# A change to a kernel

A Trainium2 kernel in Tile. Each change is traced through the code before it is run; then its result is given, and at the end why.

## The inputs

From the reference program:

~~~python
kernel_name = 'mk_adaln_ffn_d2_seqx_r8_5d5998'
~~~

The reference program's inputs, by name, type and shape:

~~~text
x: float32 [64, 32, 512]
itok_B_8_3872: int32 [64]
itok_B_2_6: int32 [64]
L0_cond_log_dt: float32 [32]
L0_cond_C: float32 [32, 64, 2]
L0_cond_log_A_real: float32 [32, 64]
L0_cond_A_imag: float32 [32, 64]
L0_cond_D: float32 [32]
L0_ffn_weight: float32 [512, 512]
L0_ffn_lora_A: float32 [8, 512, 16]
L0_ffn_lora_B: float32 [8, 16, 512]
L0_ffn_gw1: float32 [32, 512]
L0_ffn_gb1: float32 [32]
L0_ffn_ln_gamma: float32 [32]
L0_ffn_ln_beta: float32 [32]
L0_ffn_gw2: float32 [8, 32]
L0_ffn_gb2: float32 [8]
L1_cond_W_gate: float32 [1376, 512]
L1_cond_W_up: float32 [1376, 512]
L1_cond_W_down: float32 [512, 1376]
L1_cond_A_gate: float32 [1, 16, 16, 512]
L1_cond_B_gate: float32 [1, 16, 1376, 16]
L1_cond_A_up: float32 [1, 16, 16, 512]
L1_cond_B_up: float32 [1, 16, 1376, 16]
L1_cond_A_down: float32 [1, 16, 16, 1376]
L1_cond_B_down: float32 [1, 16, 512, 16]
L1_ffn_gate_w: float32 [16, 512]
L1_ffn_w_gate_up: float32 [16, 256, 512]
L1_ffn_w_down: float32 [16, 512, 128]
L1_ffn_shared_w_gate_up: float32 [1024, 512]
L1_ffn_shared_w_down: float32 [512, 512]
~~~

## The kernel

This version passes the check below. Parts that the changes do not touch are left out, as marked.

~~~python
from contextlib import ExitStack
import numpy as np
import concourse.bass as bass
import concourse.tile as tile
from concourse import mybir
from concourse._compat import with_exitstack
F32 = mybir.dt.float32
I32 = mybir.dt.int32
AF = mybir.ActivationFunctionType
ALU = mybir.AluOpType
AX = mybir.AxisListType
PSUM = bass.MemoryType.PSUM
DRAM = bass.MemoryType.DRAM
P = 128
B, H, L = 64, 32, 512
NS = 64
TB, NTB = 512, 4
HB = TB // B
NC = L // P
NT = B * H // P
E0, R0, G0 = 8, 16, 32
CAP = int(3.0 * B * H / E0)
F, NF = 1376, 11
E1 = 16
QC = P // 4
NS1 = 4
NTE = 47
NTU = 42
NA, NB = 16, 32
NQ = NA + NB
KW = 640
SLOT = 1536
GB = 8
NG, TG = B // GB, GB * H
HG = GB // 2
RK = 16
TW = HG * RK // 2
DW = L // 2 + 2 * TW
FP = NF * P
BW = L // 2
NJ = (NF + 1) // 2
NQ_A = NC + NJ
AW = 2 * RK * NQ_A
TWO_PI_HI = 6.28125
TWO_PI_LO = 2.0 * np.pi - 6.28125
LN2_HI = 0.693145751953125
LN2_LO = np.log(2.0) - 0.693145751953125
MAGIC = 12582912.0
EDGE = 3.1415925
C_ID, C_ONE, C_POS, C_L, C_R = 0, 128, 256, 304, 308
C_SGN, C_B1, C_B2, C_IOTA = 310, 311, 315, 319
C_OWN = 335
C_HALF = 339
NCONST = 355
D_UP, D_COL, D_TOK = 0, 128, 256
NDISP = 272
# ... lines 57 to 70 left out
    for at, phase in ((C_B1, p < NS), (C_B2, p >= NS)):
# ... lines 72 to 85 left out
def kernel_body(ctx: ExitStack, tc: tile.TileContext, a: dict, out: bass.AP):
    nc = tc.nc
    mm, tt, ts = nc.tensor.matmul, nc.vector.tensor_tensor, nc.vector.tensor_scalar
    stt, red = nc.vector.scalar_tensor_tensor, nc.vector.tensor_reduce
    const = ctx.enter_context(tc.tile_pool(name="const", bufs=1))
    keep = ctx.enter_context(tc.tile_pool(name="keep", bufs=1, side="right"))
    dram = ctx.enter_context(tc.tile_pool(name="dram", bufs=1, space=DRAM))
    ps_mm = ctx.enter_context(tc.tile_pool(name="ps_mm", bufs=2, space=PSUM))
    ps_td = ctx.enter_context(tc.tile_pool(name="ps_td", bufs=2, space=PSUM))
    ps_acc = ctx.enter_context(tc.tile_pool(name="ps_acc", bufs=4, space=PSUM))
    def bank(pool, name):
        return pool.tile([P, TB], F32, tag="bank", name=name)
    def over(x, n):
        return x.unsqueeze(2).to_broadcast([x.shape[0], x.shape[1], n])
    def rows(x, n):
        return x.unsqueeze(1).to_broadcast([x.shape[0], n, x.shape[1]])
    first = ExitStack()
    wl0 = first.enter_context(tc.tile_pool(name="wl0", bufs=1))
    cst = const.tile([P, NCONST], F32, name="cst")
    s4 = wl0.tile([P, 5, H], F32, name="s4")
    nc.sync.dma_start(s4, a["s4"])
    nc.sync.dma_start(cst, a["cst"])
    dsk = wl0.tile([1, H], F32, name="dsk")
    nc.gpsimd.dma_start(dsk, a["dskip"])
    ints = wl0.tile([P, 2, B], I32, name="ints")
    nc.gpsimd.dma_start(ints[:, 0, :], a["length"].partition_broadcast(P))
    nc.gpsimd.dma_start(ints[:, 1, :], a["lora_idx"].partition_broadcast(P))
    row0 = wl0.tile([P, 3 * G0 + E0], F32, name="row0")
    nc.gpsimd.dma_start(row0, a["row0"].partition_broadcast(P))
    gw2 = wl0.tile([G0, E0], F32, name="gw2")
    nc.gpsimd.dma_start(gw2, a["gw2"])
    ag = wl0.tile([P, NC, G0 + P], F32, name="ag")
    nc.gpsimd.dma_start(ag, a["ag"])
    gw = const.tile([P, NC, QC], F32, name="gw")
    nc.gpsimd.dma_start(gw, a["gw"])
    ident = cst[:, C_ID : C_ID + P]
    ones = cst[:, C_ONE : C_ONE + P]
    def col(i):
        return cst[:, i : i + 1]
    def top2(v, oh, best, low, pool):
        t, n = v.shape[1], v.shape[2]
        iota = rows(cst[:, C_IOTA : C_IOTA + n], t)
        at = pool.tile([P, t], F32, tag="top_at", name="top_at")
        cand = pool.tile([P, t, n], F32, tag="top_cand", name="top_cand")
        rest = pool.tile([P, t, n], F32, tag="top_rest", name="top_rest")
# ... lines 131 to 140 left out
    xall = keep.tile([P, NC, H, B], F32, name="xall")
# ... lines 142 to 144 left out
    w0 = wl0.tile([P, NC + 1, L], F32, name="w0")
    nc.sync.dma_start(w0, a["w0"])
    kpad = dram.tile([H, KW], F32, name="kpad")
    intf = wl0.tile([P, 2, B], F32, name="intf")
    mlen = wl0.tile([P, NC, B], F32, name="mlen")
# ... lines 150 to 153 left out
    wcond = cond.enter_context(tc.tile_pool(name="wcond", bufs=1, side="right"))
    lora = cond.enter_context(tc.tile_pool(name="lora", bufs=2, side="right"))
    stream = cond.enter_context(tc.tile_pool(name="stream", bufs=4, side="right"))
    sums_d = dram.tile([NF, P, 4 * BW], F32, name="sums_d")
    shared_d = dram.tile([P, 3 * BW], F32, name="shared_d")
    blocks = {}
    def fetch(n):
        g, j = divmod(n, NF)
        blocks[n] = stream.tile([P, 7 * BW], F32, tag="w", name=f"w_{n}")
        if g == 0:
            nc.sync.dma_start(blocks[n][:, 0 : 4 * BW], a["cw"][j])
        else:
            nc.sync.dma_start(blocks[n][:, 0 : 3 * BW], a["cw"][j][:, 0 : 3 * BW])
            nc.sync.dma_start(blocks[n][:, 3 * BW :], sums_d[j])
    def block(n, i):
        return blocks[n][:, i * BW : (i + 1) * BW]
    def combine(n):
        a11, a12, a22, a21, s2, s3, s4 = (block(n, i) for i in range(7))
        tt(s3, a11, a21, ALU.subtract)
        tt(a21, a21, a22, ALU.add)
        tt(s2, a21, a11, ALU.subtract)
        tt(s4, a12, s2, ALU.subtract)
        (nc.gpsimd if n < 2 else nc.sync).dma_start(sums_d[n], blocks[n][:, 3 * BW :])
    wn = wcond.tile([P, NF, 2, DW], F32, name="wn")
    room = [
        [lora.tile([P, 2 * FP], F32, tag="wb", name="kgen"), 2 * FP],
        [lora.tile([P, 2, NC, P], F32, tag="wr", name="kgen_more", bufs=1).rearrange("p k c t -> p (k c t)"), NC * 2 * P],
    ]
    def small(n=H):
        part = next(r for r in room if r[1] >= n)
        part[1] -= n
        return part[0][:, part[1] : part[1] + n]
    def by_head(n, k):
        return small(n * k).rearrange("p (n k) -> p n k", k=k)
    zero = small(P - 1)[:H]
    nc.gpsimd.memset(zero, 0.0)
    nc.gpsimd.dma_start(kpad[:, 0 : P - 1], zero)
    def run(*streams):
        while streams:
            streams = [x for x in streams if next(x, run) is not run]
    def exp_parts(x, n):
# ... lines 195 to 205 left out
        return m, s.bitcast(F32)
    def sine(o, theta, k, at):
        if at is None:
            yield ts(k, theta, 1.0 / (2 * np.pi), MAGIC, ALU.mult, ALU.add)
            yield ts(k, k, MAGIC, None, ALU.subtract)
        else:
            yield ts(k, theta, 1.0 / (2 * np.pi), col(at + 1), ALU.mult, ALU.add)
            yield ts(k, k, MAGIC, MAGIC, ALU.add, ALU.subtract)
        yield stt(o, k, -TWO_PI_HI, theta, ALU.mult, ALU.add)
        yield stt(o, k, -TWO_PI_LO, o, ALU.mult, ALU.add)
        if at is None:
            yield ts(o, o, -EDGE, EDGE, ALU.max, ALU.min)
            nc.scalar.activation(o, o, AF.Sin)
        else:
            yield ts(o, o, col(at + 2), col(at + 3), ALU.max, ALU.min)
            nc.scalar.activation(o, o, AF.Sin, bias=col(at))
    a_im, c_both = s4[:, 2, :], s4[:, 3:5, :]
    start = small(1)
# ... lines 224 to 226 left out
    def exponential(o, x):
        m, s = yield from exp_parts(x, H)
        yield stt(o, m, 1.0, s, ALU.add, ALU.mult)
    run(exponential(dt, s4[:, 0, :]), exponential(a_re, s4[:, 1, :]))
    im, nre = small(), small()
    tt(im, a_im, dt, ALU.mult)
    stt(nre, a_re, -1.0, dt, ALU.mult, ALU.mult)
    pos = cst[:, C_POS : C_POS + NQ]
    dec, th, kk, sn1 = (by_head(HB, NQ) for _ in range(4))
    kk2, sn2 = by_head(HB, NA), by_head(HB, NA)
    th3, k3, sn3 = (by_head(2, H) for _ in range(3))
    ksb = by_head(HB, NB)
    p_re, q_im = small(), small()
    class Kernels:
        def __init__(self, q):
            self.q, self.hs = q, slice(q * HB, (q + 1) * HB)
        def decays(self):
            tt(dec, over(nre[:, self.hs], NQ), rows(pos, HB), ALU.mult)
            nc.scalar.activation(dec, dec, AF.Exp)
        def angles(self):
            yield tt(th, over(im[:, self.hs], NQ), rows(pos, HB), ALU.mult)
            yield from sine(sn1, th, kk, C_B1)
        def more_angles(self):
            yield from sine(sn2, th[:, :, 0:NA], kk2, C_B2)
        def weighed(self):
            hs, self.wk = self.hs, kk2
            yield tt(sn1[:, :, NA:NQ], sn1[:, :, NA:NQ], dec[:, :, NA:NQ], ALU.mult)
            yield tt(self.wk, sn1[:, :, 0:NA], over(p_re[:, hs], NA), ALU.mult)
            yield tt(sn2, sn2, over(q_im[:, hs], NA), ALU.mult)
            yield tt(self.wk, self.wk, sn2, ALU.add)
            yield tt(self.wk, self.wk, dec[:, :, 0:NA], ALU.mult)
        def products(self):
            self.kp = bank(ps_td, f"kp_{self.q}")
            for i in range(HB):
                mm(self.kp[:NA, i * NB : (i + 1) * NB], self.wk[:, i, :], sn1[:, i, NA:NQ], start=True, stop=True)
        def to_memory(self):
            hs = self.hs
            nc.vector.tensor_copy(ksb[:NA], self.kp[:NA, 0 : HB * NB].rearrange("a (h b) -> a h b", b=NB))
            tt(ksb[0:1, :, 0], ksb[0:1, :, 0], dsk[:, hs], ALU.add)
            to = kpad[hs, P - 1 : P - 1 + L].rearrange("h (a b) -> a h b", b=NB)
            nc.scalar.dma_start(to, ksb[:NA])
        def steps(self):
            yield self.decays()
            yield from self.angles()
            yield from self.more_angles()
            yield from self.weighed()
    early = Kernels(0)
    rden, t0, t1 = small(), small(), small()
    def angles():
        yield early.decays()
        yield nc.vector.tensor_copy(th3[:, 0, :], im)
        yield ts(th3[:, 1, :], im, 0.5, None, ALU.mult)
        yield from sine(sn3, th3, k3, None)
        yield from early.angles()
        yield from early.more_angles()
        yield tt(t0, a_re, a_re, ALU.mult)
        yield tt(t1, a_im, a_im, ALU.mult)
        yield tt(t0, t0, t1, ALU.add)
        yield nc.vector.reciprocal(rden, t0)
        yield ts(rden, rden, 2.0, None, ALU.mult)
    def product(out, x, re, im, sign=1):
        yield tt(by_re, x, rows(re, 2), ALU.mult)
        yield tt(by_im, x, rows(im, 2), ALU.mult)
        parts = by_re[:, 0, :], by_im[:, 1, :]
        yield tt(out[0], *parts[::sign], ALU.subtract)
        yield tt(out[1], by_re[:, 1, :], by_im[:, 0, :], ALU.add)
    v, by_re, by_im = (by_head(2, H) for _ in range(3))
    def coefficients():
        m, s = yield from exp_parts(nre, H)
        e1, cm1, n_re, n_im, w0, w1 = (small() for _ in range(6))
        yield tt(e1, m, s, ALU.mult)
# ... lines 298 to 301 left out
        yield tt(n_re, n_re, cm1, ALU.add)
        yield from product((v[:, 0, :], v[:, 1, :]), c_both, n_re, n_im)
        yield from product((w0, w1), v, a_re, a_im, -1)
        yield stt(p_re, w0, col(C_SGN), rden, ALU.mult, ALU.mult)
        yield tt(q_im, w1, rden, ALU.mult)
    run(angles(), coefficients())
    run(early.weighed())
    early.products()
    nc.vector.tensor_copy(intf, ints)
    early.to_memory()
    for _ in range(5):
        mm(bank(ps_mm, "unread"), ident, xT[0][:, 0, :], start=True, stop=True)
    for j in range(NC):
        ts(mlen[:, j, :], intf[:, 0, :], col(C_L + j), None, ALU.is_gt)
    row_a, row_b = const.tile([P, B], I32, name="row_a"), const.tile([P, 3, NG], I32, name="row_b")
    own = wl0.tile([P, 3, NG], I32, name="own")
    rows_f = wl0.tile([P, B + 3 * NG], F32, name="rows_f")
    nc.gpsimd.dma_start(own, a["lora_own"])
    def table_rows():
        ts(rows_f[:, 0:B], intf[:, 1, :], float(P), col(C_L), ALU.mult, ALU.add)
        nc.vector.tensor_copy(row_a, rows_f[:, 0:B])
        nc.vector.tensor_copy(rows_f[:, B:], own.rearrange("p k g -> p (k g)"))
        up, down = rows_f[:, B : B + 2 * NG], rows_f[:, B + 2 * NG :]
        ts(up, up, float(RK), col(C_R), ALU.mult, ALU.add)
        ts(down, down, float(RK), col(C_R + 1), ALU.mult, ALU.add)
        nc.vector.tensor_copy(row_b.rearrange("p k g -> p (k g)"), rows_f[:, B:])
    class Adapters:
        def __init__(self, g):
            self.g, self.step = g, 0
            self.wa = lora.tile([P, GB, AW], F32, tag="wa", name=f"wa_{g}", bufs=1)
            self.wb = lora.tile([P, 2 * FP], F32, tag="wb", name=f"wb_{g}")
            self.wd = lora.tile([P, L], F32, tag="wd", name=f"wd_{g}")
        def rows(self, n):
            g = self.g
            for i in range(self.step, min(self.step + n, GB + 3)):
                if i < GB:
                    at = bass.IndirectOffsetOnAxis(ap=row_a[:, g * GB + i : g * GB + i + 1], axis=0)
                    to, src = self.wa[:, i, :], a["la"]
                else:
                    k = i - GB
                    at = bass.IndirectOffsetOnAxis(ap=row_b[:, k, g : g + 1], axis=0)
                    to, src = self.wd, a["ld"]
                    if k < 2:
                        to, src = self.wb[:, k * FP : (k + 1) * FP], a["lb"]
                nc.vector.memset(to[:, 0:1], 0.0)
                nc.gpsimd.indirect_dma_start(to, None, src, at)
            self.step += n
        def all(self):
            return self.wa.rearrange("p b (i q) -> p b i q", q=NQ_A), self.wb, self.wd
    def columns(g, j):
        lo = j // NJ * RK
        src = got[g][0][:, :, lo : lo + RK, NC + j % NJ].rearrange("p (h s b) r -> p s h b r", h=2, s=2)
        for half in range(2):
            at = half * (TW + L // 2)
            to = wn[:, j, :, at : at + TW].rearrange("p s (b r) -> p s b r", r=RK)
            nc.vector.tensor_copy(to, src[:, :, half])
    def gathered_down(g):
        wr = lora.tile([P, 2, NC, P], F32, tag="wr", name=f"wr_{g}", bufs=1)
        for half in range(2):
            to = wr[:, half].rearrange("p c (k b r) -> p k c b r", k=2, b=HG)
            for k in range(2):
                src = got[g][0][:, half * HG : (half + 1) * HG, k * RK : (k + 1) * RK, 0:NC]
                nc.scalar.copy(to[:, k], src.rearrange("p b r c -> p c b r"))
        return wr
    x1d = dram.tile([NTB, P, NC, TB], F32, name="x1d")
    yd = dram.tile([NTE * P, L], F32, name="yd")
    with tc.tile_pool(name="l0", bufs=1) as l0, tc.tile_pool(name="l0b", bufs=2) as l0b:
        hg = l0.tile([P, NT, G0], F32, name="hg")
        none = l0.tile([P, P], F32, name="none")
        tmp = [l0.tile([P, 4, P], F32, name=f"tmp_{tb}") for tb in range(NTB)]
        mu, var, rstd, nw = (l0.tile([P, NT], F32, name=x) for x in ("mu", "var", "rstd", "nw"))
        gates = l0.tile([P, NT, E0], F32, name="gates_sb")
        oh, best = l0.tile([P, 2, NT, E0], F32, name="oh0"), l0.tile([P, 2, NT], F32, name="best0")
        sg = l0.tile([P, 2, NT], F32, name="sg0")
        cn = bank(ps_acc, "counts")
        def convolved(tb, hl, yT):
            h = tb * HB + hl
            if h % 2 == 0:
                g = l0b.tile([P, 2, L], F32, tag="g", name=f"g_{h}", bufs=3)
                for i, n in ((0, 1), (1, 1)) if h == 0 else ((0, 2),):
                    src = kpad.offset + (h + i) * KW
                    src = bass.AP(tensor=kpad.tensor, offset=src, ap=[[1, P], [KW, n], [1, L]])
                    load = nc.sync.dma_start(g[:, i : i + n, :], src)
                if hl == HB - 2 and tb > 0:
                    with tc.issue_after(load.ins):
                        for n in ((0, 1), (2, 3), ())[tb - 1]:
                            fetch(n)
                        for j in range((tb - 1) * 4, min(tb * 4, NF)):
                            nc.sync.dma_start(wn[:, j, :, TW : TW + L // 2], a["cn"][j])
                if h == HB - 2:
                    with tc.issue_after(load.ins):
                        for later in range(1, NTB):
                            nc.sync.dma_start(xT[later], a["xT"][later])
                toeplitz.append(g)
            g = toeplitz[-1]
            y = bank(ps_mm, f"y_{h}")
            cols = slice(hl * B, (hl + 1) * B)
            for d in range(NC):
                mm(
                    y[:, d * B : NC * B],
                    g[:, h % 2, d * P : (d + 1) * P],
                    xT[tb][:, 0 : NC - d, cols],
                    start=(d == 0),
                    stop=(d == NC - 1),
                )
            tt(yT[:, :, cols], y[:, 0 : NC * B].rearrange("p (c b) -> p c b", b=B), mlen, ALU.mult)
            if tb in (1, 2):
                coming[0].rows(1)
        def by_tokens(tb, yT):
            for i in range(4):
                n = tb * 4 + i
                gt = bank(ps_td, f"gt_{n}")
                for c in range(NC):
                    mm(
                        gt[:, 0 : G0 + P],
                        yT[:, c, i * P : (i + 1) * P],
                        ag[:, c, :],
                        start=(c == 0),
                        stop=(c == NC - 1),
                    )
                tt(hg[:, n, :], gt[:, 0:G0], row0[:, 0:G0], ALU.add)
                nc.scalar.copy(tmp[tb][:, i, :], gt[:, G0 : G0 + P])
        def normed(tb):
            ns = slice(tb * 4, tb * 4 + 4)
            h, m, v, r, w = hg[:, ns, :], mu[:, ns], var[:, ns], rstd[:, ns], nw[:, ns]
            sq = l0b.tile([P, 4, G0], F32, tag="sq", name=f"sq_{tb}", bufs=1)
# ... lines 428 to 443 left out
        def turned(tb):
            tr = bank(ps_td, f"hgT_{tb}")
            for i in range(4):
                nc.tensor.transpose(tr[:G0, i * P : (i + 1) * P], hg[:, tb * 4 + i, :], ident)
            hT = l0b.tile([P, TB], F32, tag="tw", name=f"hT_{tb}")
            nc.scalar.copy(hT[:G0], tr[:G0, :])
            return hT
        def gated(tb, hT):
            gp = bank(ps_td, f"gates_{tb}")
            for i in range(4):
                mm(gp[:, i * E0 : (i + 1) * E0], hT[:G0, i * P : (i + 1) * P], gw2, start=True, stop=True)
            return gp
        def chosen(tb, gp):
            ns = slice(tb * 4, tb * 4 + 4)
            to = gates[:, ns, :]
            tt(to, gp[:, 0 : 4 * E0].rearrange("p (n e) -> p n e", e=E0), rows(row0[:, 3 * G0 :], 4), ALU.add)
            run(top2(to, oh[:, :, ns, :], best[:, :, ns], -1e30, l0))
        def counted(tb):
            for n in range(tb * 4, tb * 4 + 4):
                mm(cn[:, 0 : 2 * E0], ones, oh[:, :, n, :], start=(n == 0), stop=(n == NT - 1))
        def main(yT, ps, o, cs=range(NC)):
            for c in cs:
                mm(
                    ps,
                    w0[:, c, o * P : (o + 1) * P],
                    yT[:, c, :],
                    start=(c == 0),
                    stop=(c == NC - 1),
                )
        def added(tb, o, ps):
            tt(xT[tb][:, o, :], xT[tb][:, o, :], ps, ALU.add)
        toeplitz, coming = [], []
        for tb in range(NTB):
            if tb == 1:
                coming.append(Adapters(0))
                got = [coming[0].all()]
            yT = l0b.tile([P, NC, TB], F32, tag="yT", name=f"yT_{tb}")
            later = Kernels(tb + 1) if tb + 1 < NTB else None
            steps = later.steps() if later is not None else iter(())
            for hl in range(HB):
                convolved(tb, hl, yT)
                next(steps, None)
                next(steps, None)
                if hl == 1 and tb > 0:
                    counted(tb - 1)
                if tb == NTB - 1:
                    for j in range(hl, NF, HB):
                        columns(0, j)
            by_tokens(tb, yT)
            run(steps)
            if tb == 2:
                wr = gathered_down(0)
            ps = [bank(ps_acc, f"main_{tb}_{o}") for o in range(2)]
            main(yT, ps[0], 0)
            if later is not None:
                later.products()
            normed(tb)
            if later is not None:
# ... lines 502 to 514 left out
            if tb == NTB - 1:
                nc.scalar.activation(l0.tile([P, 1], F32, name="one_exp"), col(C_SGN), AF.Exp)
# ... lines 517 to 537 left out
        allowed = l0.tile([P, 2, E0], F32, name="allowed")
# ... lines 539 to 548 left out
        wgt = l0.tile([P, NT * E0], F32, name="wgt")
        tt(wgt, oh[:, 0, :, :].rearrange("p n e -> p (n e)"), oh[:, 1, :, :].rearrange("p n e -> p (n e)"), ALU.add)
        def weighed(tb):
            flat = tmp[tb].rearrange("p i (e r) -> p (i e) r", r=R0)
            tt(flat, flat, over(wgt[:, tb * 4 * E0 : (tb + 1) * 4 * E0], R0), ALU.mult)
        def across(tb):
            tr = bank(ps_td, f"tmpT_{tb}")
            for i in range(4):
                nc.tensor.transpose(tr[:, i * P : (i + 1) * P], tmp[tb][:, i, :], ident)
            tw = l0b.tile([P, TB], F32, tag="tw", name=f"tw_{tb}")
            nc.scalar.copy(tw, tr)
            return tw
        def raised(tb, tw):
            for o in range(NC):
                up = bank(ps_acc, f"lora_{tb}_{o}")
                mm(up, w0[:, NC, o * P : (o + 1) * P], tw, start=True, stop=True)
                added(tb, o, up)
            nc.gpsimd.dma_start(x1d[tb], xT[tb])
# ... lines 567 to 571 left out
        for tb in range(NTB):
# ... lines 573 to 578 left out
    zd = dram.tile([NT * P, L], F32, name="zd")
    wshared = ctx.enter_context(tc.tile_pool(name="wshared", bufs=1))
    sw = [wshared.tile([P, SLOT], F32, name=f"sw_{j}") for j in range(NS1)]
    for j in range(NS1):
        nc.sync.dma_start(sw[j], a["sw"][j])
    glu = ctx.enter_context(tc.tile_pool(name="glu", bufs=2))
    rt = ctx.enter_context(tc.tile_pool(name="rt", bufs=1))
    disp = rt.tile([P, NDISP], F32, name="disp")
    nc.gpsimd.dma_start(disp, a["disp"])
    lg = rt.tile([P, NT, E1], F32, name="lg")
    oh = rt.tile([P, 2, NT, E1], F32, name="oh")
    best, shr = rt.tile([P, 2, NT], F32, name="best"), rt.tile([P, 2, NT], F32, name="shr")
    mx, sm = rt.tile([P, NT], F32, name="mx"), rt.tile([P, NT], F32, name="sm")
    both = rt.tile([P, NT, E1], F32, name="both")
    posi = rt.tile([P, 2, NT], I32, name="posi")
    tok = rt.tile([P, NTE + 1], I32, name="tok")
    of_tile = rt.tile([1, NTE + 1], I32, name="of_tile")
    zT = xT
    NE = NT * E1
    def logits(q):
        lp = bank(ps_td, f"lp_{q}")
        for c in range(NC):
            for n in range(NTB):
                mine = xall[:, c, n * HB : (n + 1) * HB, q * 16 : (q + 1) * 16]
                mm(lp[n * QC : (n + 1) * QC, 0:P], gw[:, c, :], mine, start=(c == 0), stop=(c == NC - 1))
        lt = glu.tile([P, TB], F32, tag="si", name=f"lt_{q}")[:, 0:P]
        nc.scalar.copy(lt, lp[:, 0:P])
        return lt
    def by_tokens(q, lt):
        lp = bank(ps_td, f"lpt_{q}")
        nc.tensor.transpose(lp[:, 0:P], lt, ident)
        to = lg[:, q * NTB : (q + 1) * NTB, :]
        nc.vector.tensor_copy(to, lp[:, 0:P].rearrange("p (n e) -> p n e", e=QC)[:, :, 0:E1])
    def chosen(q):
# ... lines 613 to 627 left out
        tt(both[:, ns, :], o[:, 0, :, :], o[:, 1, :, :], ALU.add)
    def gate_up(ps, tb, j, which, cs=range(NC), bs=slice(0, B)):
        to = ps.rearrange("p (h b) -> p h b", b=B)[:, :, bs]
        for c in cs:
            i = which * L + c * P
            mine = xall[:, c, tb * HB : (tb + 1) * HB, bs]
            mm(to, sw[j][:, i : i + P], mine, start=(c == 0), stop=(c == NC - 1))
    halves, differences = [], []
    def differ(g):
        b11, b12, b21, b22 = (xall[:, k : k + 2, :, lo : lo + HG] for k in (0, 2) for lo in (g * GB, g * GB + HG))
        halves.append((b11, b12, b21, b22))
        t = l1.tile([P, 4, 2, P], F32, tag="t", name=f"t_{g}")
        t1, t2, t3, t4 = (t[:, i].rearrange("p c (h b) -> p c h b", b=HG) for i in range(4))
        differences.append([t[:, i] for i in range(4)])
        tt(t1, b12, b11, ALU.subtract)
        tt(t2, b22, t1, ALU.subtract)
        tt(t3, b22, b12, ALU.subtract)
        tt(t4, b21, t2, ALU.subtract)
    def combine_shared(j):
        if j == NS1 - 1:
            ssw.append(l1.tile([P, 4 * BW], F32, tag="t", name="ssw_made"))
        a11, a12, a21, a22 = (sw[j][:, i * BW : (i + 1) * BW] for i in range(4))
        s2, s3, s4 = (ssw[j - 1][:, i * BW : (i + 1) * BW] for i in range(3))
        tt(s3, a11, a21, ALU.subtract)
        tt(a21, a21, a22, ALU.add)
        tt(s2, a21, a11, ALU.subtract)
        tt(s4, a12, s2, ALU.subtract)
        if j == NS1 - 1:
            nc.sync.dma_start(shared_d, ssw[j - 1][:, 0 : 3 * BW])
    def by_blocks(to, n, i, x):
        for c in range(2):
            mm(to, block(n, i)[:, c * P : (c + 1) * P], x[:, c], start=(c == 0), stop=(c == 1))
    def adapted(g, j, r, wb):
        to = l1.tile([P, 4, 4, P], F32, tag="lo", name=f"los_{g}_{j}", bufs=1)
# ... lines 662 to 675 left out
    kept = ctx.enter_context(tc.tile_pool(name="kept", bufs=1))
    ssw = [kept.tile([P, 3 * BW], F32, name=f"ssw_{j}") for j in range(1, NS1 - 1)]
    l1s = ExitStack()
    l1 = l1s.enter_context(tc.tile_pool(name="l1c", bufs=2))
    def batches(g, c, half=None):
        lo, n = (g * GB, GB) if half is None else (g * GB + half * HG, HG)
        return xall[:, c, :, lo : lo + n]
    def ranks(g, wr):
        ps = bank(ps_td, f"r_{g}")
# ... lines 685 to 693 left out
        r = l1.tile([P, 2, P], F32, tag="r", name=f"rs_{g}")
# ... lines 695 to 698 left out
    def features(half):
        return slice(TW, DW - TW) if half == 0 else slice(0, L // 2)
    class Group:
        def __init__(self, g):
            self.g = g
            self.zp = [[bank(ps_acc, f"zp_{g}_{half}_{s}") for s in range(2)] for half in range(2)]
        def down(self, j, at):
            for half in range(2):
                lo = half * TW
                for s in range(2):
                    mm(
                        self.zp[half][s][:, 0 : DW - TW],
                        at[:, 1 - half, :],
                        wn[:, j, s, lo : lo + DW - TW],
                        start=(j == 0),
                        stop=(j == NF - 1),
                    )
        def own(self):
# ... lines 717 to 726 left out
            self.zt = [l1.tile([P, L], F32, tag="zt", name=f"zt_{self.g}_{half}", bufs=3) for half in range(2)]
# ... lines 728 to 731 left out
        def turn_own(self):
            ps = bank(ps_td, f"rdt_{self.g}")
            nc.tensor.transpose(ps[:, 0:P], rdm, ident)
            self.rd = l1.tile([P, P], F32, tag="rd", name=f"rd_{self.g}")
            nc.scalar.copy(self.rd, ps[:, 0:P])
        def adapt(self):
            zls = [bank(ps_td, f"zl_{self.g}_{half}") for half in range(2)]
            for half, zl in enumerate(zls):
                mine = slice(half * P // 2, (half + 1) * P // 2)
                mm(zl, self.rd[mine], got[self.g][2][mine], start=True, stop=True)
            for half, zl in enumerate(zls):
                zt = self.zt[half]
                tt(zt, zt, zl, ALU.add)
                n = self.g * 2 + half
                nc.sync.dma_start(zd[n * P : (n + 1) * P, :], zt)
        def turn(self):
            for half in range(2):
                ps = bank(ps_td, f"ztp_{self.g}_{half}")
                for c in range(NC):
                    nc.tensor.transpose(ps[:, c * P : (c + 1) * P], self.zt[half][:, c * P : (c + 1) * P], ident)
                lo = self.g * GB + half * HG
                copy = (nc.vector.tensor_copy, nc.scalar.copy)[half]
                copy(xall[:, :, :, lo : lo + HG], ps.rearrange("p (c h b) -> p c h b", c=NC, b=HG))
    r = ranks(0, wr)
    differ(0)
    rdm = l1.tile([P, GB * RK], F32, name="rdm", bufs=1)
    past = None
    for g in range(NG):
        wa, wb, wd = got[g]
        this = Group(g)
        before = None
        for j in range(NF):
# ... lines 764 to 776 left out
            gu = l1.tile([P, 4, P], F32, tag="gu", name=f"gus_{g}_{j}")
# ... lines 778 to 793 left out
            si = glu.tile([P, TB], F32, tag="si", name=f"si_{g}_{j}")[:, 0:TG]
            nc.scalar.activation(si, flat[:, 0:TG], AF.Silu)
            at = glu.tile([P, TB], F32, tag="at", name=f"at_{g}_{j}")[:, 0:TG]
# ... lines 797 to 840 left out
    TH = TB // 2
    def quarters(tb):
        return [xT[tb][:, k : k + 2, lo : lo + TH] for k in (0, 2) for lo in (0, TH)]
    def differing(tb, t):
        b11, b12, b21, b22 = quarters(tb)
        yield tt(t[0], b12, b11, ALU.subtract)
        yield tt(t[1], b22, t[0], ALU.subtract)
        yield tt(t[2], b22, b12, ALU.subtract)
        yield tt(t[3], b21, t[1], ALU.subtract)
    def in_place_of(tb):
        return [xT[tb][:, i, :].rearrange("p (c t) -> p c t", c=2) for i in range(4)]
    def seven(tb, j, banks, si, at, done):
        b11, b12, b21, b22 = quarters(tb)
        t1, t2, t3, t4 = diffs[tb]
        gate, up = (x.rearrange("p (k t) -> p k t", k=2) for x in (si, at))
        def products(k, *parts):
            ps = bank(banks[k % len(banks)], f"sgu_{tb}_{j}_{k}").rearrange("p (k t) -> p k t", k=2)
            for i, (w, x) in enumerate(parts):
                w = sw[j][:, w * BW :] if w < 4 else ssw[j - 1][:, (w - 4) * BW :]
                for c in range(2):
                    mm(ps[:, i, :], w[:, c * P : (c + 1) * P], x[:, c, :], start=(c == 0), stop=(c == 1))
            return ps
        ps = products(0, (0, b11), (4, t2))
        nc.scalar.copy(gate, ps)
        tt(gate[:, 1], gate[:, 1], gate[:, 0], ALU.add)
        ps = products(1, (3, t4), (5, t3))
        tt(up, ps, rows(gate[:, 1], 2), ALU.add)
        tt(up[:, 0], up[:, 0], ps[:, 1], ALU.add)
        done("gate", j)
        ps = products(2, (1, b21), (6, b22))
        tt(gate, gate, ps, ALU.add)
        ps = products(3, (2, t1))
        tt(gate[:, 1], gate[:, 1], ps[:, 0], ALU.add)
        tt(up[:, 1], up[:, 1], ps[:, 0], ALU.add)
    diffs = {}
    def shared(tb, behind=None, midway=None, hooks=None, first=None):
        op = []
        hooks = hooks or {}
        def done(*step):
            if step in hooks:
                hooks[step]()
        def down(j, at):
            if j == 0:
                op.extend(bank(ps_acc, f"op_{tb}_{o}") for o in range(NC))
            for o in range(NC):
                i = 2 * L + o * P
                mm(op[o], sw[j][:, i : i + P], at, start=(j == 0), stop=(j == NS1 - 1))
            done("down", j)
        before = None
        for j in range(NS1):
            if j > 0:
                si = glu.tile([P, TB], F32, tag="si", name=f"ssi_{tb}_{j}")
                at = glu.tile([P, TB], F32, tag="at", name=f"sat_{tb}_{j}")
                seven(tb, j, (ps_mm,) if hooks else (ps_mm, ps_mm, ps_td, ps_td), si, at, done)
                pair = [si, at]
            elif first is not None:
                pair = first()
            else:
                banks = ps_mm if hooks else (ps_mm, ps_td)[j % 2]
                pair = []
                for which in range(2):
                    pair.append(bank(banks, f"sgu_{tb}_{j}_{which}"))
                    gate_up(pair[-1], tb, j, which)
                    if which == 0:
                        done("gate", j)
            done("products", j)
            if j == 0:
                si = glu.tile([P, TB], F32, tag="si", name=f"ssi_{tb}_{j}")
                at = glu.tile([P, TB], F32, tag="at", name=f"sat_{tb}_{j}")
            nc.scalar.activation(si, pair[0], AF.Silu)
            product = tt(at, si, pair[1], ALU.mult)
            if j == 0 and tb == 1:
                diffs[tb] = in_place_of(0)
                run(differing(tb, diffs[tb]))
            if j == 0:
                x1 = pools[tb // 2].tile([P, NC, TB], F32, tag="acc", name=f"x1_{tb}")
                nc.sync.dma_start(x1, x1d[tb])
                acc.append(x1)
            done("up", j)
            if behind is not None:
                with tc.issue_after(product.ins):
                    behind(j)
            if before is not None:
                down(j - 1, before)
            before = at
            if j == 1 and midway is not None:
                midway()
        down(NS1 - 1, before)
        for o in range(NC):
            tt(x1[:, o, :], x1[:, o, :], op[o], ALU.add)
    def begun():
# ... lines 932 to 941 left out
        wbig = wide.enter_context(tc.tile_pool(name="wbig", bufs=1, side="right"))
        wall.append(wbig.tile([P, E1, SLOT], F32, name="wall"))
# ... lines 944 to 948 left out
        pools.append(ctx.enter_context(tc.tile_pool(name="early", bufs=2)))
        sums = routing.enter_context(tc.tile_pool(name="ssw", bufs=1))
        ssw[-1] = sums.tile([P, 3 * BW], F32, name="ssw_last")
        nc.gpsimd.dma_start(ssw[-1], shared_d)
        lt = logits(NG // 2 - 1)
        gate_up(pair[0], 0, 0, 0, bs=last)
        gate_up(pair[1], 0, 0, 1, bs=last)
        by_tokens(NG // 2 - 1, lt)
        t = pools[0].tile([P, NC, TB], F32, tag="acc", name="t_0").rearrange("p i (c t) -> p i c t", c=2)
        diffs[0] = [t[:, i] for i in range(4)]
        run(differing(0, diffs[0]))
        return pair
    def summed(x, n, step):
        pad, s, k = n // 2 * step, 1, 0
        while s < n:
            d = s * step
            tt(x[:, 1 - k, pad:], x[:, k, pad:], x[:, k, pad - d : pad + n * step - d], ALU.add)
            s, k = 2 * s, 1 - k
        return x[:, k, pad:]
    class Places:
        def __init__(self):
            rw = routing.enter_context(tc.tile_pool(name="rtw", bufs=1))
            self.rb = routing.enter_context(tc.tile_pool(name="rtb", bufs=2))
            self.cum = rw.tile([P, 2, NE // 2 + NE], F32, name="cum")
            self.tot, self.place = rw.tile([P, NE], F32, name="tot"), rw.tile([P, NT, E1], F32, name="place")
            self.cut = rw.tile([P, 2, E1 // 2 + E1], F32, name="cut")
            self.ntl, self.base = rw.tile([P, E1], F32, name="ntl"), rw.tile([P, E1], F32, name="base")
            self.pos, self.til, self.off = (rw.tile([P, 2, NT], F32, name=x) for x in ("pos", "til", "off"))
            self.owner = rw.tile([1, NTE + 1], F32, name="owner")
            nc.vector.memset(self.cum[:, :, 0 : NE // 2], 0.0)
            nc.vector.memset(self.cut[:, :, 0 : E1 // 2], 0.0)
            self.made = []
# ... lines 981 to 1002 left out
        def positions(self):
            pos, til, off, place = self.pos, self.til, self.off, self.place
            for k in range(2):
                tt(oh[:, k, :, :], oh[:, k, :, :], place, ALU.mult)
                red(pos[:, k, :], oh[:, k, :, :], AX.X, ALU.add)
            nc.vector.tensor_copy(posi, pos)
            ts(til, pos, 1.0 / P, -0.5 + 0.5 / P, ALU.mult, ALU.add)
            ts(til, til, MAGIC, MAGIC, ALU.add, ALU.subtract)
            stt(off, til, -float(P), pos, ALU.mult, ALU.add)
        def owners(self):
            past = self.cum[0:1].rearrange("p k n -> p (k n)").rearrange("p (t e) -> p t e", e=E1)
            at = disp[0:1, D_COL : D_COL + NTE + 1]
            tt(past, over(at, E1), rows(self.ends[0:1, :], NTE + 1), ALU.is_ge)
            red(self.owner, past, AX.X, ALU.add)
            ts(self.owner, self.owner, E1 - 1.0, None, ALU.min)
            nc.vector.tensor_copy(of_tile, self.owner)
            nc.vector.tensor_copy(of_tile[:, NTE : NTE + 1], self.ends[0:1, E1 - 1 : E1])
        def one_hot(self, i):
            k, ns = i % 2, slice(i // 2 * 4, i // 2 * 4 + 4)
            at_row = self.rb.tile([P, 4, P], F32, tag="at_row", name=f"at_row_{i}")
            at = disp[:, D_COL : D_COL + P]
            tt(at_row, rows(at, 4), over(self.off[:, k, ns], P), ALU.is_equal)
            in_tile = self.rb.tile([P, 4, NTE + 1], F32, tag="in_tile", name=f"in_tile_{i}")
            tt(in_tile, rows(at[:, 0 : NTE + 1], 4), over(self.til[:, k, ns], NTE + 1), ALU.is_equal)
            ids = disp[:, D_TOK + i // 2 * 4 : D_TOK + i // 2 * 4 + 4]
            tt(in_tile, in_tile, over(ids, NTE + 1), ALU.mult)
            self.made.append((at_row, in_tile))
# ... lines 1030 to 1043 left out
    NQ_L = 2 * NT // 4
    last_choice = chosen(NG // 2 - 1)
    def half_chosen():
        next(last_choice)
        next(last_choice)
    def begin_places():
        run(last_choice)
        places.append(Places())
        counted.append(places[0].counts())
    counted = []
    def listing(i):
        def both_engines():
            if i < NQ_L:
                places[0].one_hot(i)
            if i > 0:
                places[0].listed(i - 1)
        return both_engines
    def wflat():
        return wall[0].rearrange("p e s -> p (e s)")
    def gathered(t):
        zr = pool_of[0].tile([P, L], F32, tag="zr", name=f"zr_{t}", bufs=3)
        nc.gpsimd.indirect_dma_start(
            zr, None, zd[:, :], bass.IndirectOffsetOnAxis(ap=tok[:, t : t + 1], axis=0)
        )
        return zr
    def turned(t, zr):
        ps = bank(ps_td, f"zrp_{t}")
        for c in range(NC):
            nc.tensor.transpose(ps[:, c * P : (c + 1) * P], zr[:, c * P : (c + 1) * P], ident)
        x = pool_of[0].tile([P, NC, P], F32, tag="zx" if mm_of[0] is ps_mm else "zr", name=f"zx_{t}", bufs=2 if mm_of[0] is ps_mm else 3)
        nc.scalar.copy(x.rearrange("p c t -> p (c t)"), ps)
        return x
    def weights_of(t):
        return nc.tensor.snap(nc.tensor.value_load(of_tile[0:1, t : t + 1], min_val=0, max_val=E1 - 1) * SLOT)
    def gated(t, x, start):
        ps = bank(mm_of[0], f"egu_{t}")
        for c in range(NC):
            mm(ps[:, 0:256], x[:, c, :], wflat()[:, bass.ds(start + c * 256, 256)], start=(c == 0), stop=(c == NC - 1))
        si = pool_of[0].tile([P, P], F32, tag="esi", name=f"esi_{t}")
        nc.scalar.activation(si, ps[:, 0:P], AF.Silu)
        at = pool_of[0].tile([P, P], F32, tag="eat", name=f"eat_{t}")
        tt(at, si, ps[:, P : 2 * P], ALU.mult)
        return at
    flips = []
    def flipped(t, at):
        ps = bank(acc_of[0], f"eap_{t}")
        nc.tensor.transpose(ps[:, 0:P], at, ident)
        x = pool_of[0].tile([P, P], F32, tag="eax", name=f"eax_{t}")
        flips.append(nc.vector.tensor_copy(x, ps[:, 0:P]))
        return x
    def lowered(t, start, x):
        ps = bank(acc_of[0], f"ey_{t}")
        mm(ps, x, wflat()[:, bass.ds(start + 1024, L)], start=True, stop=True)
        y = pool_of[0].tile([P, L], F32, tag="ey", name=f"eys_{t}")
        nc.vector.tensor_copy(y, ps)
        nc.sync.dma_start(yd[t * P : (t + 1) * P, :], y)
    def worked(lo, hi, x=None, spare=iter(())):
        x = turned(lo, gathered(lo)) if x is None else x
        late, start, later = None, weights_of(lo), None
        for t in range(lo, hi):
            at = gated(t, x, start)
            if t + 1 < hi:
                later = weights_of(t + 1)
                x = turned(t + 1, gathered(t + 1))
            if late is not None:
                lowered(*late)
            late = (t, start, flipped(t, at))
            start = later
            if t >= 4:
                with tc.issue_after(flips[-1].ins):
                    next(spare, None)
        lowered(*late)
    experts, pool_of, ahead, acc_of, mm_of = ExitStack(), [], [], [ps_acc], [ps_mm]
    def more():
        routing.close()
        pool_of.append(experts.enter_context(tc.tile_pool(name="ex", bufs=2)))
        ahead.append(turned(0, gathered(0)))
        used = nc.values_load(of_tile[0:1, NTE : NTE + 1], min_val=0, max_val=NTE)
        acc_of[0] = mm_of[0] = ps_td
        with tc.If(used > NTU):
            worked(NTU, NTE)
        acc_of[0], mm_of[0] = ps_acc, ps_mm
    hooks = {
        ("up", 0): half_chosen,
        ("gate", 1): begin_places,
        ("down", 0): lambda: next(counted[0]),
        ("gate", 2): lambda: next(counted[0]),
        ("up", 2): lambda: (next(counted[0]), places[0].positions()),
        ("gate", 3): lambda: places[0].owners(),
        ("up", 3): listing(0),
    }
    shared(0, hooks=hooks, first=begun)
    steps = [("gate", 0), ("up", 0), ("gate", 1), ("up", 1), ("down", 0), ("gate", 2), ("up", 2), ("down", 1)]
    shared(1, hooks={("products", NS1 - 1): more} | {s: listing(i + 1) for i, s in enumerate(steps)})
    ordered.close()
    def last_differences():
        for tb in range(2, NTB):
            diffs[tb] = in_place_of(3 - tb)
            yield from differing(tb, diffs[tb])
    worked(0, NTU, ahead[0], spare=last_differences())
    experts.close()
    wide.close()
    pools.append(ctx.enter_context(tc.tile_pool(name="late_acc", bufs=2, side="right")))
    late = ctx.enter_context(tc.tile_pool(name="late", bufs=1, side="right"))
    ssw[-1] = late.tile([P, 3 * BW], F32, name="ssw_late")
    nc.sync.dma_start(ssw[-1], shared_d)
    with tc.tile_pool(name="fin", bufs=NT) as fin:
        order = [q * NTB + tb for tb in range(NTB) for q in range(NTB)]
        pairs = []
        def rows_of(lo, hi, held=True):
            for n in order[lo:hi]:
                g = [fin.tile([P, L], F32, tag=f"g{k}", name=f"g{k}_{n}", bufs=(NT, 6)[k]) for k in range(2)]
                for k in range(2):
                    if held:
                        nc.vector.memset(g[k][:, 0:1], 0.0)
                    at = bass.IndirectOffsetOnAxis(ap=posi[:, k, n : n + 1], axis=0)
                    nc.gpsimd.indirect_dma_start(g[k], None, yd[:, :], at)
                pairs.append(g)
        def weighed(lo, hi):
            for i in range(lo, hi):
                n, g = order[i], pairs[i]
                ts(g[0], g[0], shr[:, 0, n : n + 1], None, ALU.mult)
                stt(g[0], g[1], shr[:, 1, n : n + 1], g[0], ALU.mult, ALU.add)
        cuts = (0, 0, 3, 6, 9, 13, NT)
        def sums(j):
            weighed(cuts[j], cuts[j + 1])
            rows_of(3 * (j + 1), min(3 * (j + 2), NT))
        rows_of(0, 3, held=False)
        shared(2, behind=sums)
        def routed():
            for tb in range(NTB):
                for o in range(NC):
                    ps = bank((ps_mm, ps_td)[o % 2], f"moe_{tb}_{o}")
                    by_head = ps.rearrange("p (h b) -> p h b", b=B)
                    for q in range(4):
                        src = pairs[tb * 4 + q][0][:, o * P : (o + 1) * P]
                        nc.tensor.transpose(by_head[:, :, q * 2 * GB : (q + 1) * 2 * GB], src, ident)
                    tt(acc[tb][:, o, :], acc[tb][:, o, :], ps, ALU.add)
                    if tb < NTB - 1:
                        nc.sync.dma_start(out[tb, :, o, :], acc[tb][:, o, :])
        shared(3, behind=lambda j: sums(4 + j) if j < 2 else None, midway=routed)
        for o in range(NC):
            nc.sync.dma_start(out[3, :, o, :], acc[3][:, o, :])
def _layout(v):
    n = {k: np.asarray(x) for k, x in v.items()}
    def chunks(w, reverse=False):
        w = w.reshape(NC, P, -1)
        return (w[:, ::-1] if reverse else w).transpose(1, 0, 2)
    def reversed_cols(w):
        return w.reshape(w.shape[0], -1, P)[:, :, ::-1].reshape(w.shape)
# ... lines 1194 to 1203 left out
    own = np.stack([np.tile(own[:, 0], 2), np.tile(own[:, 1], 2), own.reshape(NG, GB)])
# ... lines 1205 to 1212 left out
    def padded(w):
        return np.concatenate([w, np.zeros((NF * P - F, w.shape[1]), w.dtype)]).reshape(NF, P, -1)
    gate, up = (
        padded(n[f"L1_cond_{name}"]).reshape(NF, P, NC, P)[..., ::-1].transpose(0, 3, 2, 1).reshape(NF, P, 2, BW)
        for name in ("W_gate", "W_up")
    )
    a["cw"] = np.concatenate([gate[:, :, 0], gate[:, :, 1], up[:, :, 1], up[:, :, 0]], 2)
    a["cn"] = padded(n["L1_cond_W_down"].T).reshape(NF, P, 2, L // 2)
    def by_row(w, nk):
        return w.reshape(E1, RK, nk, P).transpose(0, 3, 1, 2)
# ... lines 1223 to 1231 left out
    def whole(gu, dn):
        return gu.reshape(2, P, NC, P), reversed_cols(dn.T)
# ... lines 1234 to 1247 left out
def kernel(**inputs):
# ... lines 1249 to 1252 left out
    for name, x in _layout(inputs).items():
        arrays[f"in_{name}"] = x
        aps[name] = nc.dram_tensor(f"in_{name}", x.shape, mybir.dt.from_np(x.dtype), kind="ExternalInput").ap()
    out = nc.dram_tensor("out", (NTB, P, NC, TB), F32, kind="ExternalOutput").ap()
# ... lines 1257 to 1262 left out
~~~

## The check

Each version is built for the chip and then run in the instruction-level simulator with its race detector on. The run must end, and the outputs must be finite and agree with the reference within bounds. A version can fail by a data race, a semaphore race, a deadlock, NaN or inf, wrong values, a read of memory that it has not written, or a refusal by the build. The simulator fills memory that was never written with NaN and refuses most reads of bytes that still belong to an earlier tile. Tile gives a tile its slot at its first write; tiles of one tag take their slots in the order in which the code first writes them, while other ready work may be reordered; a deadlock over slots is found when the kernel is built. The race detector takes semaphore waits and drains, with what follows from them, as order. Queue order serves between TensorE's matmuls and transposes, except in the row-tile case below; on another engine it does not order a compute instruction's write after an earlier compute instruction's read, whatever the distance. It also counts as data races, when nothing orders them, two engines on one PSUM bank and 32-partition quadrant, reads included; two matmuls from different row tiles of one tiling mode into one bank and quadrant; and two Pool instructions in which different Q7 cores both read or both write the same 16 partitions, the cores being counted from each operand's start partition. A wait on an engine's compute instruction covers its earlier compute instructions. Most reads of SBUF or PSUM bytes last written under another tensor's name are refused, padding included.

## Change 1, to the kernel above

~~~diff
--- before.py
+++ after.py
@@ -235,20 +235,24 @@
     dec, th, kk, sn1 = (by_head(HB, NQ) for _ in range(4))
     kk2, sn2 = by_head(HB, NA), by_head(HB, NA)
     th3, k3, sn3 = (by_head(2, H) for _ in range(3))
-    ksb = by_head(HB, NB)
+    held = by_head(HB, NB)
     p_re, q_im = small(), small()
     class Kernels:
-        def __init__(self, q):
-            self.q, self.hs = q, slice(q * HB, (q + 1) * HB)
+        def __init__(self, h, n=HB):
+            self.n, self.hs = n, slice(h, h + n)
+            self.room = [x[:, h % HB : h % HB + n] for x in (dec, th, kk, sn1, kk2, sn2)]
         def decays(self):
-            tt(dec, over(nre[:, self.hs], NQ), rows(pos, HB), ALU.mult)
+            dec = self.room[0]
+            tt(dec, over(nre[:, self.hs], NQ), rows(pos, self.n), ALU.mult)
             nc.scalar.activation(dec, dec, AF.Exp)
         def angles(self):
-            yield tt(th, over(im[:, self.hs], NQ), rows(pos, HB), ALU.mult)
+            th, kk, sn1 = self.room[1:4]
+            yield tt(th, over(im[:, self.hs], NQ), rows(pos, self.n), ALU.mult)
             yield from sine(sn1, th, kk, C_B1)
         def more_angles(self):
-            yield from sine(sn2, th[:, :, 0:NA], kk2, C_B2)
+            yield from sine(self.room[5], self.room[1][:, :, 0:NA], self.room[4], C_B2)
         def weighed(self):
+            dec, _, _, sn1, kk2, sn2 = self.room
             hs, self.wk = self.hs, kk2
             yield tt(sn1[:, :, NA:NQ], sn1[:, :, NA:NQ], dec[:, :, NA:NQ], ALU.mult)
             yield tt(self.wk, sn1[:, :, 0:NA], over(p_re[:, hs], NA), ALU.mult)
@@ -256,12 +260,13 @@
             yield tt(self.wk, self.wk, sn2, ALU.add)
             yield tt(self.wk, self.wk, dec[:, :, 0:NA], ALU.mult)
         def products(self):
-            self.kp = bank(ps_td, f"kp_{self.q}")
-            for i in range(HB):
-                mm(self.kp[:NA, i * NB : (i + 1) * NB], self.wk[:, i, :], sn1[:, i, NA:NQ], start=True, stop=True)
+            self.kp = bank(ps_td, f"kp_{self.hs.start}")
+            for i in range(self.n):
+                mm(self.kp[:NA, i * NB : (i + 1) * NB], self.wk[:, i, :], self.room[3][:, i, NA:NQ], start=True, stop=True)
         def to_memory(self):
-            hs = self.hs
-            nc.vector.tensor_copy(ksb[:NA], self.kp[:NA, 0 : HB * NB].rearrange("a (h b) -> a h b", b=NB))
+            hs, n = self.hs, self.n
+            ksb = held[:, hs.start % HB : hs.start % HB + n]
+            nc.vector.tensor_copy(ksb[:NA], self.kp[:NA, 0 : n * NB].rearrange("a (h b) -> a h b", b=NB))
             tt(ksb[0:1, :, 0], ksb[0:1, :, 0], dsk[:, hs], ALU.add)
             to = kpad[hs, P - 1 : P - 1 + L].rearrange("h (a b) -> a h b", b=NB)
             nc.scalar.dma_start(to, ksb[:NA])
@@ -270,10 +275,10 @@
             yield from self.angles()
             yield from self.more_angles()
             yield from self.weighed()
-    early = Kernels(0)
+    early, second = Kernels(0, HB - 2), Kernels(HB - 2, 2)
     rden, t0, t1 = small(), small(), small()
     def angles():
-        yield early.decays()
+        yield Kernels(0).decays()
         yield nc.vector.tensor_copy(th3[:, 0, :], im)
         yield ts(th3[:, 1, :], im, 0.5, None, ALU.mult)
         yield from sine(sn3, th3, k3, None)
@@ -309,10 +314,14 @@
     early.products()
     nc.vector.tensor_copy(intf, ints)
     early.to_memory()
+    run(second.angles(), second.more_angles())
+    for j in range(NC):
+        ts(mlen[:, j, :], intf[:, 0, :], col(C_L + j), None, ALU.is_gt)
+    run(second.weighed())
     for _ in range(5):
         mm(bank(ps_mm, "unread"), ident, xT[0][:, 0, :], start=True, stop=True)
-    for j in range(NC):
-        ts(mlen[:, j, :], intf[:, 0, :], col(C_L + j), None, ALU.is_gt)
+    second.products()
+    second.to_memory()
     row_a, row_b = const.tile([P, B], I32, name="row_a"), const.tile([P, 3, NG], I32, name="row_b")
     own = wl0.tile([P, 3, NG], I32, name="own")
     rows_f = wl0.tile([P, B + 3 * NG], F32, name="rows_f")
@@ -478,7 +487,7 @@
                 coming.append(Adapters(0))
                 got = [coming[0].all()]
             yT = l0b.tile([P, NC, TB], F32, tag="yT", name=f"yT_{tb}")
-            later = Kernels(tb + 1) if tb + 1 < NTB else None
+            later = Kernels((tb + 1) * HB) if tb + 1 < NTB else None
             steps = later.steps() if later is not None else iter(())
             for hl in range(HB):
                 convolved(tb, hl, yT)
@@ -860,15 +869,16 @@
                 for c in range(2):
                     mm(ps[:, i, :], w[:, c * P : (c + 1) * P], x[:, c, :], start=(c == 0), stop=(c == 1))
             return ps
-        ps = products(0, (0, b11), (4, t2))
+        ps = products(0, (0, b11), (6, b22))
         nc.scalar.copy(gate, ps)
-        tt(gate[:, 1], gate[:, 1], gate[:, 0], ALU.add)
-        ps = products(1, (3, t4), (5, t3))
-        tt(up, ps, rows(gate[:, 1], 2), ALU.add)
-        tt(up[:, 0], up[:, 0], ps[:, 1], ALU.add)
+        ps = products(1, (1, b21), (4, t2))
+        tt(up[:, 0], gate[:, 0], ps[:, 1], ALU.add)
+        tt(gate[:, 0], gate[:, 0], ps[:, 0], ALU.add)
+        tt(gate[:, 1], gate[:, 1], up[:, 0], ALU.add)
         done("gate", j)
-        ps = products(2, (1, b21), (6, b22))
-        tt(gate, gate, ps, ALU.add)
+        ps = products(2, (3, t4), (5, t3))
+        tt(up[:, 1], up[:, 0], ps[:, 1], ALU.add)
+        tt(up[:, 0], up[:, 1], ps[:, 0], ALU.add)
         ps = products(3, (2, t1))
         tt(gate[:, 1], gate[:, 1], ps[:, 0], ALU.add)
         tt(up[:, 1], up[:, 1], ps[:, 0], ALU.add)
@@ -953,10 +963,10 @@
         lt = logits(NG // 2 - 1)
         gate_up(pair[0], 0, 0, 0, bs=last)
         gate_up(pair[1], 0, 0, 1, bs=last)
-        by_tokens(NG // 2 - 1, lt)
         t = pools[0].tile([P, NC, TB], F32, tag="acc", name="t_0").rearrange("p i (c t) -> p i c t", c=2)
         diffs[0] = [t[:, i] for i in range(4)]
         run(differing(0, diffs[0]))
+        by_tokens(NG // 2 - 1, lt)
         return pair
     def summed(x, n, step):
         pad, s, k = n // 2 * step, 1, 0
@@ -1060,8 +1070,8 @@
         return both_engines
     def wflat():
         return wall[0].rearrange("p e s -> p (e s)")
-    def gathered(t):
-        zr = pool_of[0].tile([P, L], F32, tag="zr", name=f"zr_{t}", bufs=3)
+    def gathered(t, tag="zr", bufs=3):
+        zr = pool_of[0].tile([P, L], F32, tag=tag, name=f"zr_{t}", bufs=bufs)
         nc.gpsimd.indirect_dma_start(
             zr, None, zd[:, :], bass.IndirectOffsetOnAxis(ap=tok[:, t : t + 1], axis=0)
         )
@@ -1117,7 +1127,7 @@
     def more():
         routing.close()
         pool_of.append(experts.enter_context(tc.tile_pool(name="ex", bufs=2)))
-        ahead.append(turned(0, gathered(0)))
+        ahead.append(gathered(0, "zx", 2))
         used = nc.values_load(of_tile[0:1, NTE : NTE + 1], min_val=0, max_val=NTE)
         acc_of[0] = mm_of[0] = ps_td
         with tc.If(used > NTU):
@@ -1134,7 +1144,9 @@
     }
     shared(0, hooks=hooks, first=begun)
     steps = [("gate", 0), ("up", 0), ("gate", 1), ("up", 1), ("down", 0), ("gate", 2), ("up", 2), ("down", 1)]
-    shared(1, hooks={("products", NS1 - 1): more} | {s: listing(i + 1) for i, s in enumerate(steps)})
+    def first_turned():
+        ahead[0] = turned(0, ahead[0])
+    shared(1, hooks={("products", NS1 - 1): more, ("down", NS1 - 2): first_turned} | {s: listing(i + 1) for i, s in enumerate(steps)})
     ordered.close()
     def last_differences():
         for tb in range(2, NTB):
~~~

### Trace

1. The hunks, in order.
 - Kernel generator: `ksb` becomes `held`. `Kernels(h, n)` works on head slices `room` of dec, th, kk, sn1, kk2, sn2. The bank name becomes `kp_{hs.start}`.
 - `early, second = Kernels(0, HB - 2), Kernels(HB - 2, 2)`. The first decays run over all 8 heads through `Kernels(0)`.
 - `second` is run after `early.to_memory()`. The `mlen` lines move ahead of the unread matmuls, and `second.products()` and `second.to_memory()` follow those matmuls.
 - `later = Kernels((tb + 1) * HB)`.
 - `seven`: products 0 to 2 are regrouped, with new adds into `gate` and `up`.
 - `begun`: `by_tokens` moves after `differing`.
 - `gathered` takes a tag. `more` gathers tile 0 into tag "zx", and `first_turned` transposes it at hook ("down", 2).

2. Head slices. HB = 512 // 64 = 8, so early covers heads 0 to 5 and second covers 6 and 7. `h % HB : h % HB + n` gives 0:6 and 6:8. For h = 8, 16, 24 it gives 0:8, the old whole buffers. `small` is called in the same order with the same sizes, so the kgen layout is unchanged.

3. Does second read anything unwritten? Its dec[:, 6:8] comes from `Kernels(0).decays()`, whose room is the full 8 heads. Its th, kk and sn1 come from `second.angles()`, and kk2 and sn2 from `second.more_angles()`. `run` steps round robin. The first `next` on angles performs the th multiply, and only then does the first `next` on more_angles read `self.room[1][:, :, 0:NA]`, so the traced order is write, then read. The Sin activation follows the last yield and runs on the next `next`, before that stream is dropped. `p_re` and `q_im` were finished by `run(angles(), coefficients())`. Every operand has a writer.

4. `self.wk` is set in `weighed`, which both objects run before `products`. In `products` the loop over n uses `self.wk[:, i]` and `self.room[3][:, i, NA:NQ]`, both relative to the slice. For second, i = 0, 1 fills columns 0:64 of bank kp_6. Each matmul is a complete group with start=True over disjoint columns, so a bank-wide clearing of written bits harms nothing; the Trainium skill's PSUM page says that `first_mm` clears bits and not data.

5. `to_memory` for second: the copy takes `kp[:16, 0:64]` as [16, 2, 32] into `held[:, 6:8]`. The skip add is [1, 2] against `dsk[:, 6:8]`. The DMA goes to kpad[6:8, 127:639], viewed [16, 2, 32]. Shapes agree. The copy has one PSUM source on Vector, which is legal. ps_td has two slots, and kp_0 and kp_6 are released by their copies, ahead of gt_0.

6. Could a Toeplitz load read kpad rows 6 and 7 before second's DMA? In `convolved(0, 6)` the load covers rows 6 and 7 (n = 2), traced after `second.to_memory()`. For h = 4 it covers rows 4 and 5, ending at 5*640 + 638, short of row 6. At h = 0 the two loads take rows 0 and 1. Each overlaps only writes traced before it, and Tile orders overlapping accesses of that DRAM tile. The zero columns 0:127 are written for all rows by the unchanged line. Reads end at column 127 + 511 = 638, the last column written.

7. `held` is rewritten by Kernels(8) after both scalar DMAs read it. Those are ordinary tile accesses, so Tile places the waits. At tb = 2, `gathered_down(0)` takes the wr slot while products follow; the buffers touched afterwards are the ones touched before the change, in the same places. `self.q` is gone, and the printed code uses it nowhere else; lines 502 to 514 are left out.

8. The moved `mlen` reads `intf`, copied just above. Its first consumer is `convolved`, later. This closes at once.

9. `seven` algebra. After `combine_shared`, weights 0..6 are a11, a12, s1 = a21+a22, a22, s2, s3, s4. Call P1 = a11·b11, P2 = a12·b21, P3 = s4·b22, P4 = a22·t4 with t4 = b21 − t2, P5 = s1·t1, P6 = s2·t2, P7 = s3·t3. The targets, from the old lines:
 - gate0 = P1+P2
 - gate1 = P1+P6+P3+P5
 - up0 = P1+P6+P7+P4
 - up1 = P1+P6+P7+P5

 New: product 0 gives gate = [P1, P3]. Product 1 is [P2, P6]: up0 = P1+P6, gate0 = P1+P2, gate1 = P3+P1+P6. Product 2 is [P4, P7]: up1 = up0+P7, then up0 = up1+P4 = P1+P6+P7+P4. Product 3 adds P5 to gate1 and up1. All four targets match. `up[:, 0]` reads gate0 before gate0 is changed, and up1 is taken before up0 is overwritten. Each add has at most one PSUM input; the Trainium skill's PSUM page allows a VectorE instruction at most one.

10. Banks in `seven`. For tb 0 and 1 only ps_mm (2 slots) serves. Product 2 needs product 0's slot, freed by the scalar copy; product 3 needs product 1's, freed by adds traced before it. No cycle. For tb 2 and 3 the pools are mm, mm, td, td, as before. First writes are still si, then at, both ahead of `done("gate", j)`, so slot order in glu is unchanged.

11. `begun`: lt is written in `logits` and read by the moved transpose. No other "si" tile is first written between. `lg` is consumed by `last_choice`, whose first `next` is in `half_chosen` at ("up", 0), after `begun` returns. `differing` writes pools[0] and touches neither lt nor ps_td.

12. Hook timing in shared(1). At j = 3: gate, then ("products", 3) runs `more`, then `down(2)` fires ("down", 2), and `first_turned` finds `ahead[0]` set. `steps` holds ("down", 0) and ("down", 1) only, so the merged dict loses no entry. listing(8) runs at ("down", 1) in j = 2, so `tok` is complete before the gather.

13. Slots of "zx" (bufs 2; both shapes 512 fp32, 2 KiB per partition). zr_0 takes one, zx_0 the other. Inside the If, `mm_of[0]` is ps_td, so `turned` uses "zr" and no zx tile is made. At `first_turned`, `mm_of[0]` is ps_mm again, so x is "zx". zx_1 needs zr_0's slot, whose readers are the zrp_0 transposes, already issued and dependent on nothing later. zx_2 waits for the gated(0) matmuls, traced earlier. No deadlock over slots. The gather writes the whole [P, L] under name zr_0, so the transposes read their own tile; they wait for its DMA.

14. `ps_td` at ("down", 2): shared(1) uses ps_mm and ps_acc, and the If's banks end inside it, so zrp_0 has a slot. The `ex` pool reuses routing's bytes, including ssw_last, whose last reads are the j = 3 products traced before `more`; Tile makes the gather wait for that release. `worked(0, NTU, ahead[0])` evaluates its argument after shared(1), so it receives the turned tile.

15. Weighing. No fault was found. The riskiest new access is the Toeplitz load of kpad rows 6 and 7, closed by `second.to_memory()` being traced before `convolved` with an overlapping region. Next is zr_0 sharing the "zx" tag across the If, closed by two slots and readers traced before zx_1. The forecast is a pass.

Verdict before the run: it passes the check (chance of passing: 88 in 100).

### Result

The version passed the check. It also gave the right result on a Trainium2 chip.

## Why change 1 passed

A near version deadlocked:

~~~text
DeadlockException: Deadlock detected!
Tile zr_42_6529 (needed by I-6528, BassTileConditionalBlock from kernel.py::1133) is waiting for a slot of tag 'zr' of pool 'ex' (bufs=3); only 1 of that tag's slots is held (by zr_0_6510), but this control-flow block can't start until as many are free as its body uses.
If the tiles on a line above must be live at the same time, raise bufs= for their tag or give some of them another tag.
  line 1269, in kernel: with tile.TileContext(nc) as tc:
~~~

From that version to this one:

~~~diff
--- before.py
+++ after.py
@@ -1071,6 +1071,6 @@
     def wflat():
         return wall[0].rearrange("p e s -> p (e s)")
-    def gathered(t):
-        zr = pool_of[0].tile([P, L], F32, tag="zr", name=f"zr_{t}", bufs=3)
+    def gathered(t, tag="zr", bufs=3):
+        zr = pool_of[0].tile([P, L], F32, tag=tag, name=f"zr_{t}", bufs=bufs)
         nc.gpsimd.indirect_dma_start(
             zr, None, zd[:, :], bass.IndirectOffsetOnAxis(ap=tok[:, t : t + 1], axis=0)
@@ -1128,5 +1128,5 @@
         routing.close()
         pool_of.append(experts.enter_context(tc.tile_pool(name="ex", bufs=2)))
-        ahead.append(gathered(0))
+        ahead.append(gathered(0, "zx", 2))
         used = nc.values_load(of_tile[0:1, NTE : NTE + 1], min_val=0, max_val=NTE)
         acc_of[0] = mm_of[0] = ps_td
~~~

The place most likely to break is tile 0's gather, now held across the conditional. `more` gathers tile 0 before `with tc.If(used > NTU)`, but `turned(0, ahead[0])` runs only later, in `first_turned`. Inside the block `mm_of[0]` is `ps_td`, so `turned` picks tag "zr" with 3 slots for its output too, and `gathered(t)` uses "zr" by default. The body therefore uses all three "zr" slots.

The deciding rule is in the message: a control-flow block "can't start until as many are free as its body uses". In the near version `ahead.append(gathered(0))` put zr_0 under "zr". The message has zr_42 waiting while one slot is held by zr_0, and zr_0's reader is issued only after the block. That is a cycle, found at build, so nothing of it reached a chip.

`ahead.append(gathered(0, "zx", 2))` moves zr_0 to a tag the body never takes. Its two slots then hold zr_0 and zx_0; zx_1 needs only the finished transposes of zr_0. Before the change `turned(0, gathered(0))` stood ahead of the block, so zr_0's reader came first and only a "zx" tile stayed live.

The regrouped sums in `seven` give the same four totals, and the kpad rows 6 and 7 are written before `convolved(0, 6)` loads them.

The trace in hindsight. The forecast was right. Step 13 decided it: inside the If `turned` uses "zr" and makes no "zx" tile, so zr_0 holds nothing the block wants. It did not name the rule that the block waits for all slots its body uses; the near version's message supplies that. Rechecked: 8 heads split 6 and 2, row end 5*640 + 638, the four sums of step 9, `listing(8)` at ("down", 1), two "zx" slots. Step 11 rested partly on left-out lines of `begun` and `chosen`, and step 14's `ps_td` claim on those of `listed`; the pass settles these for the simulator, and the chip run gave the right result.

To carry over. When a tile's last reader is moved past a `tc.If`, count the slots of its tag that the block's body uses, with the tag chosen by the state set for that body: a tile held across the block that the body itself does not use must leave that many free, or sit under a tag the body does not take.
